# A change to a kernel

A Trainium2 kernel in raw Bass for eight cores. Each change is traced through the code before it is run; then its result is given, and at the end why.

## The inputs

The reference program's inputs, by name, type and shape, before any split over the cores:

~~~text
L0_attn_x: float32 [4, 1024, 128]
L0_attn_Wq: float32 [6, 128, 128]
L0_attn_bq: float32 [6, 128]
L0_attn_Wk: float32 [6, 128, 128]
L0_attn_bk: float32 [6, 128]
L0_attn_Wv: float32 [6, 128, 128]
L0_attn_bv: float32 [6, 128]
L0_attn_Wo: float32 [6, 128, 128]
L0_attn_bo: float32 [6, 128]
L0_attn_omega: float32 [6, 8, 8]
L0_attn_g1: float32 [6, 128]
L0_attn_be1: float32 [6, 128]
L0_attn_W1: float32 [6, 128, 512]
L0_attn_bf1: float32 [6, 512]
L0_attn_W2: float32 [6, 512, 128]
L0_attn_bf2: float32 [6, 128]
L0_attn_g2: float32 [6, 128]
L0_attn_be2: float32 [6, 128]
L0_ffn_qweights: int32 [6, 128, 128]
L0_ffn_scales: float32 [6, 128, 8]
L0_ffn_biases: float32 [6, 128]
L0_ffn_lora_a: float32 [6, 32, 128]
L0_ffn_lora_b: float32 [6, 128, 32]
L0_ffn_ln_gamma: float32 [3, 128]
L0_ffn_ln_beta: float32 [3, 128]
~~~

## The kernel

This version passes the check below. Parts that the changes do not touch are left out, as marked.

~~~python
import concourse.bass as bass
from concourse import mybir
from contextlib import ExitStack
F32 = mybir.dt.float32
F32R = mybir.dt.float32r
I32 = mybir.dt.int32
ACT = mybir.ActivationFunctionType
ALU = mybir.AluOpType
CORES = 8
LAYERS, HEADS, D, FF, DH, M2 = 6, 16, 128, 512, 8, 8
SEQUENCES, LENGTH = 4, 1024
CH = 128
HALF = CH // 2
CPT = 2
TOK = CPT * CH
NBLK = LENGTH // TOK
OWN = NBLK // 2
TASKS = LAYERS * NBLK
PREFIX = range(TASKS - NBLK, TASKS - OWN)
HT_ = HEADS // 2
SLOT = 16
DEN = 8
FT = FF // 128
QBLK = 3
NW = 2 * QBLK
# ... lines 26 to 29 left out
S_X = float(DH) ** -0.25
# ... lines 31 to 33 left out
ITERATIONS = range(-1, TASKS)
STEADY = [("LK", 0, (1,)), ("VP", 0, (3,)), ("XD", 3, (6,)), ("T", 1, (7,)), ("W1b", 2, (4,)), ("SC0", 0, (0, 1, 2, 3)),
# ... lines 36 to 44 left out
START_BANK, TABLES_BANK = 2, 5
# ... lines 46 to 57 left out
def prior(t, back=1):
# ... lines 59 to 66 left out
def count_fills():
    found, held_before, n, held = {}, {}, {}, {}
    order = [(step, it - lag) for it in ITERATIONS for step, lag, _ in STEADY if runs(step, it - lag)]
# ... lines 70 to 80 left out
NORMS = [("in", p) for p in range(NBLK)] + [
    (what, p) for what in ("attn", "x1", *(f"q{k}" for k in range(QBLK)), "h") for p in range(OWN)]
NORM = {what: n for n, what in enumerate(NORMS)}
CENTRED = {NORM[what, p]: n + 1 for n, (what, p) in enumerate((w, p) for w, p in NORMS if w in ("attn", "h"))}
# ... lines 85 to 102 stand in the diff
    def sem(name):
        return ctx.enter_context(nc.semaphore(name))
    with ctx:
        XI = sb("x_in_tok", [128, NBLK, CPT, D])
# ... lines 107 to 133 stand in the diff
        QB = sb("q_bias_row", [1, NW, D])
        QBS = sb("q_bias_sum", [1, D])
        QBC = sb("q_bias_first_two", [128, 1])
        GATE = sb("prefix_gate", [128, 1])
        IDN = sb("identity", [128, 128])
# ... lines 139 to 141 left out
        PARM = sb("head_parity", [128, 2])
        PB = sb("other_head_bias", [128, 2])
        NHALF = sb("minus_half", [128, CPT])
        OMR = sb("omega_rows", [DH, LAYERS, M2])
# ... lines 146 to 181 left out
        NMV = sb("norm_mean_var", [128, NBUF, CPT, 2])
        NVE = sb("norm_var_eps", [128, NBUF, CPT])
# ... lines 184 to 193 stand in the diff
        P = ctx.enter_context(nc.psum_tensor("banks", [128, 8, 512], F32))
        def rows(table, l):
            return table[:, l, :].unsqueeze(1).to_broadcast([128, CPT, D])
        def half(step, t, i=0):
            return P[:, banks_of(step, t)[0], TOK * i:TOK * i + TOK]
        def chunks(step, t):
            return half(step, t).rearrange("p (s e) -> p s e", s=CPT)
        def whole(step, t):
            return P[:, banks_of(step, t)[0], :]
        def attn_bank(s):
            return P[:, ATTN_BANK + s, 0:TOK].rearrange("p (f i) -> p f i", f=2)
        def by_chunk(ap):
# ... lines 206 to 213 stand in the diff
            return P[0:32, 1 + w // 4, D * (w % 4):D * (w % 4) + D]
        def weight_bank(w):
            return P[:, 3 if w < 4 else 1, D * (w % 4):D * (w % 4) + D]
        def q_half(what, p):
            bank, i = what
            return P[:, 4 * p + bank, TOK * i:TOK * i + TOK]
# ... lines 220 to 239 stand in the diff
        wf_hi = sem("w_1_hi_ready"); wf_lo = sem("w_1_lo_ready")
        dq_step = sem("dequantised"); lb_full = sem("lora_b_full"); lb_ready = sem("lora_b_ready")
# ... lines 242 to 252 left out
        kv_masked = sem("chunk_state_ready"); state_0 = sem("state_first_ready"); state_1 = sem("state_second_ready")
# ... lines 254 to 261 left out
        hf_ready = [sem(f"h_feat_ready_{p}") for p in range(OWN)]
        l1_full = [sem(f"first_product_full_{p}") for p in range(OWN)]
# ... lines 264 to 271 stand in the diff
            wait(eng, drained[banks_of(step, t)[0]], FILL[step, t])
        def claim(eng, step, t, which=slice(None)):
            for bank, held in list(zip(banks_of(step, t), HELD_BEFORE[step, t]))[which]:
                if held is not None and held[0] in ("SC0", "SC1"):
                    eng.wait_ge(scores_masked, 4 * nth(held[1]) - (3 if held[0] == "SC0" else 1) + bank // 2)
                elif held is not None and held[0] == "AV":
                    eng.wait_ge(o_copied, nth(held[1]))
                elif held is not None:
                    emptied(eng, *held)
        def attended(eng, t):
            if full_task(t):
                eng.wait_ge(av_done, nth(t))
        def column(name, n):
            return COL[:, COLUMNS[name] + n:COLUMNS[name] + n + 1]
        def v_pair(buf, s, t, g):
            heads = VP[:, buf, s, HT_ * t:HT_ * t + HT_, :].rearrange("p (a b) (q c) -> p a (b q) c", b=2, c=SLOT)
            return heads[:, g, 0::3, :]
# ... lines 289 to 352 stand in the diff
                    ins.then_inc(filled[banks_of(step, t)[0]], 1)
                def keep_warm(n, bank=WARM_BANK):
                    for _ in range(n):
                        nc.tensor.matmul(P[:, bank, 0:CH], IDN[:, :], IDN[:, :], start=True, stop=True)
                def scores(t, f):
# ... lines 358 to 361 left out
                    first, second = slice(0, HALF), slice(HALF, CH)
# ... lines 363 to 379 left out
                def attend(t):
# ... lines 381 to 384 left out
                    pe.wait_ge(state_0, t + 1)
# ... lines 386 to 396 left out
                    for f in range(2):
                        for par in range(2):
                            for s in range(CPT):
                                at = 0 if s else 2 * CH
# ... lines 401 to 418 left out
                def key_values(t):
                    claim(pe, "KV", t)
                    emptied(pe, "KT", t)
                    if t == 0:
                        pe.wait_ge(consts, ALL_CONSTS)
                        pe.wait_ge(col_ready, 1)
# ... lines 425 to 461 left out
                def attention_by_token(t):
                    claim(pe, "T", t)
                    pe.wait_ge(o_copied, nth(t))
                    for s in range(CPT):
                        for f in range(2):
                            at = CH * (2 * s + f)
                            ins = nc.tensor.transpose(whole("T", t)[:, at:at + CH], OS[:, s, f, :], IDN[:, :])
                    fill("T", t, ins)
                def keys_by_token(t):
                    claim(pe, "KT", t)
                    emptied(pe, "LK", t)
                    for s in range(CPT):
                        for f in range(2):
                            at = CH * (2 * s + f)
                            ins = nc.tensor.transpose(whole("KT", t)[:, at:at + CH], PK[:, t % 2, f, CH * s:CH * s + CH],
                                                      IDN[:, :])
                    fill("KT", t, ins)
                def attention_by_feature(t):
                    emptied(pe, "T", t)
# ... lines 481 to 487 stand in the diff
                    transposes(t, "HT", N1[:, t % 2])
                def first_product(t, step, tiles):
# ... lines 490 to 493 left out
                    for i, f in enumerate(tiles):
                        for n, (w, h) in enumerate(((WFH, HFH), (WFH, HFL), (WFL, HFH))):
                            ins = nc.tensor.matmul(half(step, t, i), w[:, l % 2, 128 * f:128 * f + 128], h[:, buf, :],
                                                   start=(n == 0), stop=(n == 2))
                    fill(step, t, ins)
# ... lines 499 to 505 stand in the diff
                        for f in range(FT):
                            ins = nc.tensor.matmul(chunks("W2", t)[:, s, :], Y[:, t % 2, f, CH * s:CH * s + CH],
                                                   WD[:, l, f, :], start=(f == 0), stop=(f == FT - 1))
                    fill("W2", t, ins)
                def x_by_feature(t):
# ... lines 511 to 513 left out
                    else:
# ... lines 515 to 521 stand in the diff
                    pe.wait_ge(om_in, 16)
                    pe.wait_ge(rep_ready, 1)
# ... lines 524 to 533 stand in the diff
                        logits(it, "LK", 1)
                        values(it)
                    if feeds(it - 3):
# ... lines 537 to 542 stand in the diff
                        first_product(it - 2, "W1b", (2, 3))
# ... lines 544 to 565 left out
                    if full_task(it - 1):
# ... lines 567 to 576 stand in the diff
                def lora_weights(first, last):
                    pe.wait_ge(dq_step, 2)
                    pe.wait_ge(lb_ready, 1)
                    for w in range(first, last):
                        nc.tensor.matmul(weight_bank(w), QW[:, w, :], IDN[:, :], start=True, stop=False)
# ... lines 582 to 601 left out
                def add_row(what, row, p):
                    first = what[1] == 0 or what == SUM
# ... lines 604 to 641 left out
                def end():
# ... lines 643 to 657 left out
                    pe.wait_ge(qb_in, 16)
# ... lines 659 to 699 left out
                    for p in range(OWN):
                        add_second(QBLK - 1, p)
                pe.wait_ge(consts, IDENTITY)
                keep_warm(WARM_UP)
                for it in ITERATIONS:
                    layers(it)
# ... lines 706 to 718 stand in the diff
                def lines_squares(t, step, n):
                    full(act, step, t)
                    if n == 0:
                        if prior(t) is not None:
                            full(act, "LQ", prior(t))
                    elif t > 0:
                        full(act, "LK", t - 1)
                    if t == 0:
                        act.wait_ge(bias_done, 1)
# ... lines 728 to 754 left out
                def keys_by_token(t):
# ... lines 756 to 759 left out
                    if t == 0:
                        act.wait_ge(gate_in, 16)
                    drain("KT", t, nc.scalar.activation(KTK[:, t % 2].rearrange("p s f i -> p (s f i)"), whole("KT", t),
                                                        ACT.Identity, scale=scale))
                def attn_copy(t):
# ... lines 765 to 767 left out
                    nc.scalar.activation(OS[:, :].rearrange("p s f i -> p s (f i)"), P[:, ATTN_BANK:ATTN_BANK + CPT, 0:TOK],
                                         ACT.Copy).then_inc(o_copied, 1)
                def attention_features(t):
# ... lines 771 to 773 left out
                    drain("AT", t, nc.scalar.activation(by_chunk(AF[:, :]), chunks("AT", t), ACT.Copy))
                def x_features(t):
                    full(act, "XD", t)
                    to, hi = by_chunk(XT[:, t % NBLK, :]), by_chunk(XH[:, t % 2, :])
                    if t in INPUTS:
                        nc.scalar.activation(hi, chunks("XD", t), ACT.Copy)
                        drain("XD", t, nc.scalar.activation(to, chunks("XD", t), ACT.Copy))
# ... lines 781 to 791 left out
                def hidden_layer(t, step, tiles):
                    full(act, step, t)
                    if prior(t, 2) is not None:
                        full(act, "W2", prior(t, 2))
                    for i, f in enumerate(tiles):
# ... lines 797 to 805 stand in the diff
                        ins = nc.scalar.activation(LBT[:, w[0]:w[-1] + 1, :].rearrange("p w d -> p (w d)"),
                                                   P[0:32, 1 + n, 0:D * len(w)], ACT.Copy)
                    ins.then_inc(lb_ready, 1)
                def lora_weights(n):
                    w = range(0, 4) if n == 0 else range(4, NW)
                    act.wait_ge(we_full, n + 1)
                    nc.scalar.activation(WE[:, w[0]:w[-1] + 1, :].rearrange("p w d -> p (w d)"),
                                         P[:, 1 if n else 3, 0:D * len(w)], ACT.Copy).then_inc(we_ready, 1)
                def second_weight_rows():
                    act.wait_ge(wr_full, 1)
                    nc.scalar.activation(WR[:, :, :].rearrange("p w d -> p (w d)"),
                                         P[:, WEIGHT_ROWS_BANK, 0:D * (QBLK - 1)], ACT.Copy).then_inc(wr_ready, 1)
                def folded_weights():
                    act.wait_ge(wm_full, 1)
                    nc.scalar.activation(WM[:, :, :].rearrange("p w d -> p (w d)"),
                                         P[:, FOLDED_BANK, 0:D * (QBLK - 1)], ACT.Copy).then_inc(wm_ready, 1)
                def layers(it):
# ... lines 823 to 844 left out
                    if full_task(it - 1):
# ... lines 846 to 860 stand in the diff
                def h_by_features(p):
                    act.wait_ge(ht_full[p], 1)
                    nc.scalar.activation(HF[:, 0, p, :], q_half(H_T, p), ACT.Copy).then_inc(hf_ready[p], 1)
# ... lines 864 to 868 left out
                def gelu(k, p):
                    act.wait_ge(gt_full[p], k + 1)
                    nc.scalar.activation(GF[:, k % 2, p, :], q_half(G_T, p), ACT.Gelu, bias=column("ln_b", k),
                                         scale=column("ln_g", k)).then_inc(gelu_done[p], 1)
# ... lines 873 to 899 left out
            def _(dve):
                nc.vector.memset(VP[:, :, :, :, :], 0.0).then_inc(zeroed, 1)
                def statistics(n, src):
                    for s in range(CPT):
                        nc.vector.bn_stats(NST[:, s, :], src[:, s, :]).then_inc(n_stats, 1)
# ... lines 905 to 917 left out
                def omega_by_head():
                    dve.wait_ge(consts, HEAD_ROWS)
                    dve.wait_ge(om_full, 1)
                    nc.vector.tensor_tensor(om[0:64, :, :, 0, :],
                                            omega_bank().unsqueeze(2).to_broadcast([64, LAYERS, HT_, M2]),
                                            HM8[0:64, :].unsqueeze(1).unsqueeze(3).to_broadcast([64, LAYERS, HT_, M2]),
                                            ALU.mult).then_inc(om_step, 1)
                def logit_weights():
# ... lines 926 to 928 left out
                    nc.vector.tensor_scalar(OM[64:128, :, :].rearrange("p l (h c) -> p l h c", h=HT_),
                                            HM8[64:128, :].unsqueeze(1).unsqueeze(3)
                                            .to_broadcast([64, LAYERS, HT_, 2 * M2]),
                                            -0.5, None, ALU.mult).then_inc(om_step, 1)
                def parities():
                    dve.wait_ge(consts, HEAD_BLOCKS)
                    heads = BDM[:, :].rearrange("p (g a c) -> p a g c", a=2, c=SLOT)[:, :, :, 0]
                    nc.vector.tensor_reduce(PARM[:, :], heads, mybir.AxisListType.X, ALU.add).then_inc(par_ready, 1)
# ... lines 937 to 945 stand in the diff
                    attended(dve, t - 2)
                    dve.wait_ge(scores_full, 4 * (nth(t) - 1) + 2 * f + pair + 1)
                    banks = slice(2 * pair, 2 * pair + 2)
                    nc.vector.tensor_tensor(SM[:, t % 2, f, banks, :], P[:, banks, 0:3 * CH],
                                            MASK[:, :, :].rearrange("p a i -> p (a i)").unsqueeze(1)
                                            .to_broadcast([128, 2, 3 * CH]), ALU.mult).then_inc(scores_masked, 1)
                def divide(t):
# ... lines 953 to 955 left out
                    nc.vector.tensor_scalar(DN[:, 0, :], o[:, :, DEN], DEN_EPS, None, ALU.add).then_inc(den_step, 1)
# ... lines 957 to 961 left out
                    nc.vector.tensor_tensor(AK[:, :, :].rearrange("p s (h d) -> p (s h) d", d=DH), o[:, :, 0:DH],
                                            DN[:, 1, :].unsqueeze(2).to_broadcast([128, CPT * HEADS, DH]),
                                            ALU.mult).then_inc(drained[banks_of("T", t)[0]], 1)
                def statistics_1(t):
# ... lines 966 to 972 left out
                    nc.vector.tensor_scalar(VE1[:, buf, :], MV1[:, buf, :, 1], LN_EPS, None, ALU.add).then_inc(var_1, 1)
                def statistics_2(t):
# ... lines 975 to 981 left out
                    nc.vector.tensor_scalar(VE2[:, buf, :], MV2[:, buf, :, 1], LN_EPS, None, ALU.add).then_inc(var_2, 1)
# ... lines 983 to 1000 left out
                def add_state(t):
                    full(dve, "KV", t)
                    buf = t % 2
                    own = PARM[:, :].unsqueeze(1).unsqueeze(3).to_broadcast([128, 2 * CPT, 2, SLOT])
# ... lines 1005 to 1010 left out
                    if t % NBLK == 0:
                        nc.vector.tensor_copy(SF[:, buf, 0], KVM[:, 0]).then_inc(state_0, 1)
                    else:
                        nc.vector.tensor_tensor(SF[:, buf, 0], SF[:, 1 - buf, 1], KVM[:, 0], ALU.add).then_inc(state_0, 1)
                    dve.wait_ge(state_0, t + 1)
                    attended(dve, t - 1)
# ... lines 1017 to 1023 stand in the diff
                    if t >= 2:
                        full(dve, "KV", t - 2)
                    for s in range(CPT):
# ... lines 1027 to 1033 stand in the diff
                    dve.wait_ge(xk_ready, fed(t - NBLK))
                    nc.vector.tensor_tensor(R1[:, t % 2], chunks("WO", t), XK[:, t % NBLK], ALU.add) \
                        .then_inc(drained[banks_of("WO", t)[0]], 1)
                    emptied(dve, "WO", t)
                    statistics_1(t)
                def feed_forward_sum(t):
                    full(dve, "W2", t)
                    dve.wait_ge(h1b_ready, nth(t))
                    nc.vector.tensor_tensor(R2[:, t % 2], chunks("W2", t), H1B[:, t % 2], ALU.add) \
                        .then_inc(drained[banks_of("W2", t)[0]], 1)
                    emptied(dve, "W2", t)
                    statistics_2(t)
                def h1_lo(t):
                    emptied(dve, "HT", t)
# ... lines 1048 to 1058 stand in the diff
                    v = QW[:, :, :].rearrange("p w (g c) -> p w g c", c=16)
                    nc.vector.tensor_tensor(v, v, QSC[:, :, :].unsqueeze(3).to_broadcast([128, NW, 8, 16]), ALU.mult) \
                        .then_inc(dq_step, 1)
                def layers(it):
# ... lines 1063 to 1086 left out
                    if it == O1 - 1:
                        second_biases()
# ... lines 1089 to 1095 stand in the diff
                    ins.then_inc(gain_out, 1)
                def output_bias(p):
                    t = TASKS - OWN + p
# ... lines 1099 to 1123 left out
                def input_statistics(p):
                    dve.wait_ge(n_out, NORM["attn", p] + 1)
# ... lines 1126 to 1133 left out
                def second_biases():
                    nc.vector.tensor_tensor(QBC[:, :], column("qb", 1), column("qb", 3), ALU.add).then_inc(qbc_ready, 1)
                    dve.wait_ge(qb_in, 16)
                    nc.vector.tensor_tensor(QBS[:, :], QB[:, 1, :], QB[:, 3, :], ALU.add).then_inc(qbs_step, 1)
                    dve.wait_ge(qbs_step, 1)
                    nc.vector.tensor_tensor(QBS[:, :], QBS[:, :], QB[:, 5, :], ALU.add).then_inc(qbs_ready, 1)
# ... lines 1140 to 1177 left out
                        output(p)
                dve.wait_ge(consts, IDENTITY)
# ... lines 1180 to 1186 stand in the diff
                other_head_bias()
                for it in ITERATIONS:
                    layers(it)
                end()
            @block.gpsimd
            def _(pool):
                def select(t, op, pattern, base, mult, fill, n):
                    pool.wait_ge(consts, n)
                    pool.affine_select(out=t, in_=t, compare_op=op, fill=fill, base=base, pattern=pattern,
                                       channel_multiplier=mult).then_inc(consts, 1)
# ... lines 1197 to 1200 left out
                def weights_qk_lo(l):
                    pool.wait_ge(wq_hi, l + 1)
                    nc.gpsimd.tensor_tensor(WQL[:, l % 2, :], WQK[:, l, :], WQH[:, l % 2, :].bitcast(F32), ALU.subtract) \
                        .then_inc(wq_lo, 1)
                def weights_1_lo(l):
                    pool.wait_ge(wf_hi, l + 1)
                    nc.gpsimd.tensor_tensor(WFL[:, l % 2, :], WF[:, l, :], WFH[:, l % 2, :].bitcast(F32), ALU.subtract) \
                        .then_inc(wf_lo, 1)
# ... lines 1209 to 1211 left out
                def layer_rstd_2(t):
                    pool.wait_ge(var_2, nth(t))
# ... lines 1214 to 1220 stand in the diff
                    pool.wait_ge(norm_2, n)
                    own = XK[:, t % NBLK]
                    nc.gpsimd.tensor_tensor(own, N2[:, t % 2], rows(G2, l), ALU.mult).then_inc(gain_2, 1)
                    pool.wait_ge(gain_2, n)
                    nc.gpsimd.tensor_tensor(own, own, rows(BE2, l), ALU.add).then_inc(xk_ready, 1)
# ... lines 1226 to 1229 left out
                def h1_tokens(t):
# ... lines 1231 to 1234 left out
                    nc.gpsimd.tensor_tensor(H1B[:, buf], N1[:, buf], rows(G1, l), ALU.mult).then_inc(gain_1, 1)
                    pool.wait_ge(gain_1, n)
                    nc.gpsimd.tensor_tensor(H1B[:, buf], H1B[:, buf], rows(BE1, l), ALU.add).then_inc(h1b_ready, 1)
                def layers(it):
# ... lines 1239 to 1252 left out
                    if it == 0:
                        weights_1_lo(0)
                        h1_table(0)
                    elif it > 0 and (it + 1) % NBLK == 0 and l < LAYERS:
# ... lines 1257 to 1267 stand in the diff
                    h1_tokens(O1)
                    rstd(NORM["attn", 0])
                    layer_rstd_2(O1)
# ... lines 1271 to 1281 stand in the diff
                pool.memset(NHALF[:, :], -0.5).then_inc(consts, 1)
                select(IDN[:, :], ALU.not_equal, [[-1, 128]], 0, 1, 1.0, 2)
# ... lines 1284 to 1304 left out
                            pool.memset(VP[:, buf, s, par::2, SLOT * par + DEN], 1.0).then_inc(consts, 1)
# ... lines 1306 to 1331 stand in the diff
~~~

## The check

Each version is built for the chip and then run in the instruction-level simulator with its race detector on. The run must end, and the outputs must be finite and agree with the reference within bounds. A version can fail by a data race, a semaphore race, a deadlock, NaN or inf, wrong values, a read of memory that it has not written, or a refusal by the build. The simulator fills memory that was never written with NaN and refuses most reads of bytes that still belong to an earlier tile. The race detector takes semaphore waits and drains, with what follows from them, as order. Queue order serves between TensorE's matmuls and transposes, except in the row-tile case below; on another engine it does not order a compute instruction's write after an earlier compute instruction's read, whatever the distance. It also counts as data races, when nothing orders them, two engines on one PSUM bank and 32-partition quadrant, reads included; two matmuls from different row tiles of one tiling mode into one bank and quadrant; and two Pool instructions in which different Q7 cores both read or both write the same 16 partitions, the cores being counted from each operand's start partition. A wait on an engine's compute instruction covers its earlier compute instructions. Most reads of SBUF or PSUM bytes last written under another tensor's name are refused, padding included.

## Change 1, to the kernel above

~~~diff
--- before.py
+++ after.py
@@ -85,18 +85,18 @@
 NBUF = 4
 COLUMNS, at = {}, 0
 for name, n in (("g1", LAYERS), ("be1", LAYERS), ("g2", LAYERS), ("be2", LAYERS), ("bf1", LAYERS * FT),
-                ("ln_g", QBLK), ("ln_b", QBLK), ("qb", NW)):
+                ("ln_g", QBLK), ("ln_b", QBLK), ("qb", NW), ("bq", LAYERS), ("bk", LAYERS)):
     COLUMNS[name] = at
     at += n
 NCOL = at
 IDENTITY, HEAD_ROWS, HEAD_BLOCKS, CAUSAL = 3, 8, 12, 14
 ALL_CONSTS = CAUSAL + 2 * CPT * 2
-ROWS_HERE = 16 * 6
+ROWS = ("bv", "bv", "bo", "g1", "be1", "bf2", "g2", "be2")
+EARLY_ROWS = 3
 def wait(eng, sem, value):
     if value > 0:
         eng.wait_ge(sem, value)
-def sandwich(nc, gate, x, Wq, bq, Wk, bk, Wv, bv, Wo, bo, omega, g1, be1, W1, bf1, W2, bf2, g2, be2,
-             qw, qscale, qbias, lora_a, lora_b, ln_g, ln_b, out):
+def sandwich(nc, gate, x, w_attn, w_ffn, layer_rows, tables, omega, q_int, q_scales_b, lora_a, q_bias, out):
     ctx = ExitStack()
     def sb(name, shape, dt=F32):
         return ctx.enter_context(nc.sbuf_tensor(name, shape, dt))
@@ -107,27 +107,17 @@
         XK = sb("x_tok", [128, NBLK, CPT, D])
         XT = sb("x_feat", [128, NBLK, TOK])
         X1 = sb("x1_tok", [128, OWN, CPT, D])
-        WQK = sb("w_qk", [128, LAYERS, 2 * D])
+        WA = sb("w_attn", [128, LAYERS, 4 * D])
         WQH = sb("w_qk_hi", [128, 2, 2 * D], F32R)
         WQL = sb("w_qk_lo", [128, 2, 2 * D], F32R)
         OM = sb("w_logits", [128, LAYERS, D])
         TABLES = sb("tables_by_row", [NCOL, D])
         COL = sb("tables_by_feature", [128, NCOL])
-        BQKR = sb("b_qk_by_row", [2 * LAYERS, D])
         BQK = sb("b_qk", [128, 2 * LAYERS])
-        WV = sb("w_v", [128, LAYERS, D])
-        WO = sb("w_o", [128, LAYERS, D])
-        WF = sb("w_1", [128, LAYERS, FF])
+        WFD = sb("w_ffn", [128, LAYERS, 2, FF])
         WFH = sb("w_1_hi", [128, 2, FF], F32R)
         WFL = sb("w_1_lo", [128, 2, FF], F32R)
-        WD = sb("w_2", [128, LAYERS, FT, D])
-        BV = sb("bv_rows", [128, LAYERS, D])
-        BO = sb("bo_rows", [128, LAYERS, D])
-        G1 = sb("g1_rows", [128, LAYERS, D])
-        BE1 = sb("be1_rows", [128, LAYERS, D])
-        BF2 = sb("bf2_rows", [128, LAYERS, D])
-        G2 = sb("g2_rows", [128, LAYERS, D])
-        BE2 = sb("be2_rows", [128, LAYERS, D])
+        LROWS = sb("layer_rows", [128, LAYERS, len(ROWS), D])
         WE = sb("w_eff", [128, NW, D])
         WR = sb("w_eff_rows", [128, QBLK - 1, D])
         WM = sb("w_eff_folded", [128, QBLK - 1, D])
@@ -184,10 +174,16 @@
         NRS = sb("norm_rstd", [128, NBUF, CPT])
         QI = sb("q_int", [128, NW, D], I32)
         QW = sb("q_weights", [128, NW, D])
-        QSC = sb("q_scales", [128, NW, 8])
+        QSB = sb("q_scales_lora_b", [128, NW * (8 + 32)])
         LA = sb("lora_a", [32, NW, D])
-        LB = sb("lora_b", [128, NW, 32])
         LBT = sb("lora_b_by_rank", [32, NW, D])
+        WQK, WV, WO = WA[:, :, 0:2 * D], WA[:, :, 2 * D:3 * D], WA[:, :, 3 * D:4 * D]
+        WF = WFD[:, :, 0, :]
+        WD = WFD[:, :, 1, :].rearrange("p l (t d) -> p l t d", t=FT)
+        BV = LROWS[:, :, 0:CPT, :]
+        BO, G1, BE1, BF2, G2, BE2 = (LROWS[:, :, ROWS.index(name), :] for name in ("bo", "g1", "be1", "bf2", "g2", "be2"))
+        QSC = QSB[:, 0:NW * 8].rearrange("p (w g) -> p w g", w=NW)
+        LB = QSB[:, NW * 8:NW * (8 + 32)].rearrange("p (w r) -> p w r", w=NW)
         HF = XN[:, :, :, :].rearrange("p (b q) s f -> p b q (s f)", q=OWN)
         RQ, NQ = KTK[:, 0], KTK[:, 1]
         GF = QS[:, :, :].rearrange("p (b q) i -> p b q i", q=OWN)
@@ -206,8 +202,6 @@
             return ap.rearrange("p (s e) -> p s e", s=CPT)
         def omega_bank():
             return P[0:HT_ * DH, START_BANK, 0:LAYERS * M2].rearrange("p (l m) -> p l m", l=LAYERS)
-        def bias_bank():
-            return P[:, START_BANK, HALF:HALF + 2 * LAYERS]
         def tables_bank():
             return P[:, TABLES_BANK, 0:NCOL]
         def rank_bank(w):
@@ -220,20 +214,18 @@
         H_T, SUM, G_T = (0, 0), (0, 1), (2, 0)
         L_1 = [((1, 3)[k % 2], k // 2) for k in range(QBLK)]
         x_in = [sem(f"x_in_{p}") for p in range(NBLK)]
-        om_in = sem("omega_in"); tables_in = sem("tables_in"); bqk_in = sem("b_qk_in"); gate_in = sem("gate_in")
-        wqk_in = [sem(f"w_qk_in_{n}") for n in ("first", "rest")]
-        wv_in = [sem(f"w_v_in_{n}") for n in ("first", "rest")]
-        wo_in = [sem(f"w_o_in_{n}") for n in ("first", "rest")]
-        wf_in = [sem(f"w_1_in_{n}") for n in ("first", "rest")]
-        wd_in = [sem(f"w_2_in_{n}") for n in ("first", "rest")]
-        bv_in = [sem(f"bv_rows_in_{n}") for n in ("first", "rest")]
-        bo_in = sem("bo_row_in_first"); rows_in = [sem(f"rows_in_{n}") for n in ("first", "rest")]
+        om_in = sem("omega_in"); tables_in = sem("tables_in"); gate_in = sem("gate_in")
+        qk_in = [sem(f"w_attn_in_{l}") for l in range(LAYERS)]
+        vo_in = [sem("w_vo_in_first")] + qk_in[1:]
+        ffn_in = [sem(f"w_ffn_in_{l}") for l in range(LAYERS)]
+        rows_in = [sem(f"rows_in_{l}") for l in range(LAYERS)]
+        bvo_in = [sem("bv_bo_rows_in_first")] + rows_in[1:]
         q_in = sem("q_in"); qb_in = sem("q_bias_in")
         stored = sem("stored")
         consts = sem("consts"); par_ready = sem("head_parity_ready"); zeroed = sem("values_zeroed")
         pb_ready = sem("other_head_bias_ready")
         rep_ready = sem("repeat_rows_ready"); om_full = sem("omega_repeated"); om_step = sem("logit_weights_step")
-        bqk_full = sem("b_qk_by_feature"); bias_done = sem("b_qk_scaled")
+        bias_done = sem("b_qk_scaled")
         tables_t = sem("tables_transposed"); col_ready = sem("tables_ready")
         bo_added = sem("be2_bo_ready"); bf2_added = sem("be1_bf2_ready")
         wq_hi = sem("w_qk_hi_ready"); wq_lo = sem("w_qk_lo_ready")
@@ -264,8 +256,8 @@
         gt_full = [sem(f"normed_feat_full_{p}") for p in range(OWN)]
         gelu_done = [sem(f"gelu_ready_{p}") for p in range(OWN)]
         sum_full = [sem(f"sum_full_{p}") for p in range(OWN)]
-        def weights_here(eng, arrived, l, parts=1):
-            eng.wait_ge(arrived[min(l, 1)], 16 * parts)
+        def weights_here(eng, arrived, l):
+            eng.wait_ge(arrived[l], 16)
         def full(eng, step, t):
             wait(eng, filled[banks_of(step, t)[0]], FILL[step, t])
         def emptied(eng, step, t):
@@ -289,64 +281,34 @@
         with nc.Block() as block:
             @block.sync
             def _(sp):
-                quarters = x.rearrange("(p q i) f -> p i q f", q=2 * CPT, i=HALF)
-                out_quarters = out.rearrange("(p q i) f -> p i q f", q=2 * CPT, i=HALF)
                 def tokens(p):
-                    sp.dma_start(XI[0:HALF, p], quarters[p, :, 0::3]).then_inc(x_in[p], 16)
-                    sp.dma_start(XI[HALF:CH, p], quarters[p, :, 1:3]).then_inc(x_in[p], 16)
-                def weights(dst, src, arrived, l):
-                    layers = slice(0, 1) if l == 0 else slice(1, LAYERS)
-                    sp.dma_start(dst[:, layers], src[layers].rearrange("l d e -> d l e")).then_inc(arrived[l], 16)
-                def second_weights(l):
-                    layers = slice(0, 1) if l == 0 else slice(1, LAYERS)
-                    for f in range(FT):
-                        sp.dma_start(WD[:, layers, f, :], W2[layers, 128 * f:128 * f + 128, :]
-                                     .rearrange("l f d -> f l d")).then_inc(wd_in[l], 16)
-                def row(dst, src, arrived, l):
-                    layers = slice(0, 1) if l == 0 else slice(1, LAYERS)
-                    sp.dma_start(dst[:, layers], src[layers].partition_broadcast(128)).then_inc(arrived, 16)
+                    sp.dma_start(XI[:, p], x[p]).then_inc(x_in[p], 16)
+                def after_state(t):
+                    sp.wait_ge(state_0, t + 1)
                 tokens(0)
-                weights(WQK[:, :, 0:D], Wq, wqk_in, 0)
-                weights(WQK[:, :, D:2 * D], Wk, wqk_in, 0)
-                for n, src in enumerate((bq, bk)):
-                    sp.dma_start(BQKR[LAYERS * n:LAYERS * n + LAYERS, :], src).then_inc(bqk_in, 16)
+                sp.dma_start(WA[:, 0, 0:2 * D], w_attn[0, :, 0:2 * D]).then_inc(qk_in[0], 16)
                 tokens(1)
-                weights(WV, Wv, wv_in, 0)
-                row(BV, bv, bv_in[0], 0)
                 for p in range(2, NBLK):
                     tokens(p)
-                for table, src in (("g1", g1), ("be1", be1), ("g2", g2), ("be2", be2),
-                                   ("bf1", bf1.rearrange("l (t f) -> (l t) f", t=FT)), ("ln_g", ln_g), ("ln_b", ln_b),
-                                   ("qb", qbias)):
-                    at = COLUMNS[table]
-                    sp.dma_start(TABLES[at:at + src.shape[0], :], src).then_inc(tables_in, 16)
-                row(BO, bo, bo_in, 0)
-                weights(WO, Wo, wo_in, 0)
-                weights(WF, W1, wf_in, 0)
-                for table, src in ((G1, g1), (BE1, be1), (BF2, bf2)):
-                    row(table, src, rows_in[0], 0)
-                second_weights(0)
-                for table, src in ((G2, g2), (BE2, be2)):
-                    row(table, src, rows_in[0], 0)
-                for table, src in ((BO, bo), (G1, g1), (BE1, be1), (BF2, bf2), (G2, g2), (BE2, be2)):
-                    row(table, src, rows_in[1], 1)
-                row(BV, bv, bv_in[1], 1)
-                weights(WQK[:, :, 0:D], Wq, wqk_in, 1)
-                weights(WQK[:, :, D:2 * D], Wk, wqk_in, 1)
-                weights(WV, Wv, wv_in, 1)
-                weights(WO, Wo, wo_in, 1)
-                weights(WF, W1, wf_in, 1)
-                second_weights(1)
-                sp.dma_start(QI[:, :, :], qw.rearrange("w o d -> o w d")).then_inc(q_in, 16)
-                sp.dma_start(QSC[:, :, :], qscale.rearrange("w o g -> o w g")).then_inc(q_in, 16)
-                sp.dma_start(LA[:, :, :], lora_a.rearrange("w r d -> r w d")).then_inc(q_in, 16)
-                sp.dma_start(LB[:, :, :], lora_b.rearrange("w o r -> o w r")).then_inc(q_in, 16)
-                sp.dma_start(QB[:, :, :], qbias.unsqueeze(0)).then_inc(qb_in, 16)
+                sp.dma_start(LROWS[:, 0, EARLY_ROWS:], layer_rows[0, EARLY_ROWS:].partition_broadcast(128)) \
+                    .then_inc(rows_in[0], 16)
+                sp.dma_start(WFD[:, 0], w_ffn[0]).then_inc(ffn_in[0], 16)
+                for l in range(1, LAYERS):
+                    after_state(NBLK * l - 4)
+                    sp.dma_start(WA[:, l], w_attn[l]).then_inc(qk_in[l], 16)
+                    after_state(NBLK * l - 3)
+                    sp.dma_start(LROWS[:, l], layer_rows[l].partition_broadcast(128)).then_inc(rows_in[l], 16)
+                    after_state(NBLK * l - 2)
+                    sp.dma_start(WFD[:, l], w_ffn[l]).then_inc(ffn_in[l], 16)
+                after_state(TASKS - 5)
+                sp.dma_start(QI[:, :, :], q_int).then_inc(q_in, 16)
+                sp.dma_start(QSB[:, :], q_scales_b).then_inc(q_in, 16)
+                sp.dma_start(LA[:, :, :], lora_a).then_inc(q_in, 16)
+                sp.dma_start(QB[:, :, :], q_bias).then_inc(qb_in, 16)
                 for p in range(OWN):
                     sp.wait_ge(n_out, NORM["h", p] + 1)
-                    sp.dma_start(out_quarters[p, :, 0::3], XK[0:HALF, OWN + p]).then_inc(stored, 16)
-                    sp.dma_start(out_quarters[p, :, 1:3], XK[HALF:CH, OWN + p]).then_inc(stored, 16)
-                sp.wait_ge(stored, 2 * 16 * OWN)
+                    sp.dma_start(out[p], XK[:, OWN + p]).then_inc(stored, 16)
+                sp.wait_ge(stored, 16 * OWN)
             @block.tensor
             def _(pe):
                 def fill(step, t, ins):
@@ -481,7 +443,7 @@
                     transposes(t, "AT", AK)
                 def out_projection(t):
                     emptied(pe, "AT", t)
-                    weights_here(pe, wo_in, t // NBLK)
+                    weights_here(pe, vo_in, t // NBLK)
                     by_token(t, "WO", AF, WO[:, t // NBLK, :])
                 def h1_by_feature(t):
                     pe.wait_ge(norm_1, nth(t))
@@ -499,7 +461,7 @@
                 def second_product(t):
                     l = t // NBLK
                     claim(pe, "W2", t)
-                    weights_here(pe, wd_in, l, FT)
+                    weights_here(pe, ffn_in, l)
                     emptied(pe, "W1a", t)
                     emptied(pe, "W1b", t)
                     for s in range(CPT):
@@ -515,7 +477,7 @@
                         pe.wait_ge(norm_2, nth(t))
                         transposes(t, "XD", N2[:, t % 2])
                 def values(t):
-                    weights_here(pe, wv_in, t // NBLK)
+                    weights_here(pe, vo_in, t // NBLK)
                     emptied(pe, "XD", t - NBLK)
                     by_token(t, "VP", XT[:, t % NBLK], WV[:, t // NBLK, :])
                 def logit_tables():
@@ -524,10 +486,8 @@
                     nc.tensor.matmul(omega_bank().rearrange("p l m -> p (l m)"),
                                      REP[:, :, :].rearrange("p h d -> p (h d)"),
                                      OMR[:, :, :].rearrange("p l m -> p (l m)"), start=True, stop=True).then_inc(om_full, 1)
-                    pe.wait_ge(bqk_in, 16 * 2)
-                    nc.tensor.transpose(bias_bank(), BQKR[:, :], IDN[0:2 * LAYERS, 0:2 * LAYERS]).then_inc(bqk_full, 1)
                 def feature_tables():
-                    pe.wait_ge(tables_in, 16 * 8)
+                    pe.wait_ge(tables_in, 16)
                     nc.tensor.transpose(tables_bank(), TABLES[:, :], IDN[0:NCOL, 0:NCOL]).then_inc(tables_t, 1)
                 def layers(it):
                     if any_task(it):
@@ -537,6 +497,7 @@
                         x_by_feature(it - 3)
                     if it == -1:
                         logit_tables()
+                        feature_tables()
                     if full_task(it - 1):
                         attention_by_token(it - 1)
                     if full_task(it - 2):
@@ -567,10 +528,8 @@
                         h1_by_feature(it - 1)
                     if full_task(it):
                         attend(it)
-                    if it == -1:
-                        feature_tables()
                 def lora_b_by_rank():
-                    pe.wait_ge(q_in, 64)
+                    pe.wait_ge(q_in, 48)
                     for w in range(NW):
                         ins = nc.tensor.transpose(rank_bank(w), LB[:, w, :], IDN[:, :])
                     ins.then_inc(lb_full, 1)
@@ -706,13 +665,17 @@
                 end()
             @block.scalar
             def _(act):
-                act.dma_start(OMR[:, :, :], omega.rearrange("l d m -> d l m")).then_inc(om_in, 16)
+                act.dma_start(OMR[:, :, :], omega).then_inc(om_in, 16)
+                act.dma_start(TABLES[:, :], tables).then_inc(tables_in, 16)
+                act.dma_start(WA[:, 0, 2 * D:], w_attn[0, :, 2 * D:]).then_inc(vo_in[0], 16)
+                act.dma_start(LROWS[:, 0, 0:EARLY_ROWS], layer_rows[0, 0:EARLY_ROWS].partition_broadcast(128)) \
+                    .then_inc(bvo_in[0], 16)
                 act.dma_start(GATE[:, :], gate).then_inc(gate_in, 16)
                 def weights_qk(l):
-                    weights_here(act, wqk_in, l, 2)
+                    weights_here(act, qk_in, l)
                     nc.scalar.activation(WQH[:, l % 2, :], WQK[:, l, :], ACT.Copy).then_inc(wq_hi, 1)
                 def weights_1(l):
-                    weights_here(act, wf_in, l)
+                    weights_here(act, ffn_in, l)
                     nc.scalar.activation(WFH[:, l % 2, :], WF[:, l, :], ACT.Copy).then_inc(wf_hi, 1)
                 def drain(step, t, ins):
                     ins.then_inc(drained[banks_of(step, t)[0]], 1)
@@ -797,9 +760,6 @@
                         ins = nc.scalar.activation(Y[:, t % 2, f, :], half(step, t, i), ACT.Relu,
                                                    bias=column("bf1", t // NBLK * FT + f))
                     drain(step, t, ins)
-                def feature_tables():
-                    act.wait_ge(tables_t, 1)
-                    nc.scalar.activation(COL[:, :], tables_bank(), ACT.Copy).then_inc(col_ready, 1)
                 def lora_b_by_rank():
                     act.wait_ge(lb_full, 1)
                     for n, w in enumerate((range(0, 4), range(4, NW))):
@@ -846,15 +806,13 @@
                         h1_features(it - 1)
                     if full_task(it + 1):
                         phi_q(it + 1)
-                    if it == -1:
-                        feature_tables()
                     if it == 0:
                         weights_1(0)
-                    l = (it + 1) // NBLK + 1
+                    l = it // NBLK + 1
                     if it >= 0 and l < LAYERS:
-                        if (it + 1) % NBLK == 2:
+                        if it % NBLK == 2:
                             weights_qk(l)
-                        if (it + 1) % NBLK == 3:
+                        if it % NBLK == 3:
                             weights_1(l)
                     if it == O1:
                         nc.scalar.activation(GELU[:, :], COL[:, 0:1], ACT.Gelu)
@@ -937,9 +895,11 @@
                 def other_head_bias():
                     dve.wait_ge(par_ready, 1)
                     nc.vector.tensor_scalar(PB[:, :], PARM[:, :], -1.0, -OTHER_HEAD, ALU.add, ALU.mult).then_inc(pb_ready, 1)
-                def scaled_biases():
-                    dve.wait_ge(bqk_full, 1)
-                    nc.vector.tensor_scalar(BQK[:, :], bias_bank(), S_X, None, ALU.mult).then_inc(bias_done, 1)
+                def feature_tables():
+                    dve.wait_ge(tables_t, 1)
+                    nc.vector.tensor_scalar(BQK[:, :], tables_bank()[:, COLUMNS["bq"]:], S_X, None, ALU.mult) \
+                        .then_inc(bias_done, 1)
+                    nc.vector.tensor_copy(COL[:, :], tables_bank()).then_inc(col_ready, 1)
                 def mask(t, f, pair):
                     if t == 0:
                         dve.wait_ge(consts, CAUSAL)
@@ -1017,7 +977,7 @@
                     nc.vector.tensor_tensor(SF[:, buf, 1], SF[:, buf, 0], KVM[:, 1], ALU.add).then_inc(state_1, 1)
                 def values(t):
                     full(dve, "VP", t)
-                    dve.wait_ge(bv_in[min(t // NBLK, 1)], 16)
+                    dve.wait_ge(bvo_in[t // NBLK], 16)
                     if t == 0:
                         dve.wait_ge(zeroed, 1)
                     attended(dve, t - 2)
@@ -1027,7 +987,7 @@
                         dst = VP[:, t % 2, s].rearrange("p (a b) (q c) -> p a (b q) c", b=2, c=SLOT)
                         ins = nc.vector.tensor_tensor(
                             dst[:, :, 0::3, 0:DH], chunks("VP", t)[:, s, :].rearrange("p (a b d) -> p a b d", b=2, d=DH),
-                            BV[:, t // NBLK, :].rearrange("p (a b d) -> p a b d", b=2, d=DH), ALU.add)
+                            BV[:, t // NBLK, s, :].rearrange("p (a b d) -> p a b d", b=2, d=DH), ALU.add)
                     ins.then_inc(drained[banks_of("VP", t)[0]], 1)
                 def attention_sum(t):
                     full(dve, "WO", t)
@@ -1048,11 +1008,11 @@
                     nc.vector.tensor_tensor(HFL[:, t % 2, :], HF1[:, :], HFH[:, t % 2, :].bitcast(F32), ALU.subtract) \
                         .then_inc(hf_lo, 1)
                 def input_normalised(p):
-                    dve.wait_ge(x_in[p], 32)
+                    dve.wait_ge(x_in[p], 16)
                     statistics(NORM["in", p], XI[:, p])
                     normalise(NORM["in", p], XN[:, p], XI[:, p])
                 def dequantise():
-                    dve.wait_ge(q_in, 64)
+                    dve.wait_ge(q_in, 48)
                     nc.vector.tensor_scalar(QW[:, :, :], QI[:, :, :], 1.0 / 7.5, -1.0, ALU.mult, ALU.add) \
                         .then_inc(dq_step, 1)
                     dve.wait_ge(dq_step, 1)
@@ -1089,7 +1049,7 @@
                         dequantise()
                 def output_gain(p):
                     t = TASKS - OWN + p
-                    dve.wait_ge(rows_in[1], ROWS_HERE)
+                    dve.wait_ge(rows_in[LAYERS - 1], 16)
                     for s in range(CPT):
                         ins = nc.vector.scalar_tensor_tensor(RQ[:, p, s, :], R2[:, t % 2, s, :], MV2[:, t % 2, s, 0:1],
                                                              G2[:, LAYERS - 1, :], ALU.subtract, ALU.mult)
@@ -1180,7 +1140,7 @@
                 nc.vector.tensor_copy(REP[:, :, :], IDN[0:DH, 0:DH].unsqueeze(1).to_broadcast([DH, HT_, DH])) \
                     .then_inc(rep_ready, 1)
                 input_normalised(0)
-                scaled_biases()
+                feature_tables()
                 omega_by_head()
                 logit_weights()
                 parities()
@@ -1214,7 +1174,7 @@
                     nc.gpsimd.tensor_tensor(RS2[:, t % 2, :], VE2[:, t % 2, :], NHALF[:, :], ALU.pow).then_inc(rstd_2, 1)
                 def input_tokens(p):
                     pool.wait_ge(n_out, NORM["in", p] + 1)
-                    pool.wait_ge(bo_in, 16)
+                    pool.wait_ge(bvo_in[0], 16)
                     nc.gpsimd.tensor_tensor(XK[:, p], XN[:, p], rows(BO, 0), ALU.add).then_inc(xk_ready, 1)
                 def x_tokens(t):
                     l, n = t // NBLK, nth(t)
@@ -1257,11 +1217,12 @@
                         h1_table(l)
                     if it >= 0 and it % NBLK == 2 and it // NBLK + 1 < LAYERS:
                         x_table(it // NBLK)
-                    if it >= 0 and l + 1 < LAYERS:
-                        if (it + 1) % NBLK == 2:
-                            weights_qk_lo(l + 1)
-                        if (it + 1) % NBLK == 3:
-                            weights_1_lo(l + 1)
+                    after = it // NBLK + 1
+                    if it >= 0 and after < LAYERS:
+                        if it % NBLK == 2:
+                            weights_qk_lo(after)
+                        if it % NBLK == 3:
+                            weights_1_lo(after)
                 def end():
                     layer_rstd_1(O1)
                     layer_rstd_2(O0)
@@ -1271,11 +1232,12 @@
                     for n in range(NORM["attn", 1], len(NORMS)):
                         rstd(n)
                 def h1_table(l):
-                    pool.wait_ge(rows_in[min(l, 1)], 16 * (5 if l == 0 else 6))
+                    pool.wait_ge(rows_in[l], 16)
                     nc.gpsimd.tensor_tensor(BE1[:, l, :], BE1[:, l, :], BF2[:, l, :], ALU.add).then_inc(bf2_added, 1)
                     pool.wait_ge(bf2_added, l + 1)
                 def x_table(l):
-                    pool.wait_ge(rows_in[1], ROWS_HERE)
+                    pool.wait_ge(bvo_in[l + 1], 16)
+                    pool.wait_ge(rows_in[l], 16)
                     nc.gpsimd.tensor_tensor(BE2[:, l, :], BE2[:, l, :], BO[:, l + 1, :], ALU.add).then_inc(bo_added, 1)
                     pool.wait_ge(bo_added, l + 1)
                 pool.memset(IDN[:, :], 0.0).then_inc(consts, 1)
@@ -1306,26 +1268,45 @@
                 for it in ITERATIONS:
                     layers(it)
                 end()
-SHARED = ["Wq", "bq", "Wk", "bk", "Wv", "bv", "Wo", "bo", "omega", "g1", "be1", "W1", "bf1", "W2", "bf2", "g2", "be2"]
-NAMES = [f"L0_attn_{n}" for n in SHARED] + [f"L0_ffn_{n}" for n in
-         ("qweights", "scales", "biases", "lora_a", "lora_b", "ln_gamma", "ln_beta")]
+def laid_out(inputs):
+    import numpy as np
+    attn = {name[len("L0_attn_"):]: np.asarray(a) for name, a in inputs.items() if name.startswith("L0_attn_")}
+    ffn = {name[len("L0_ffn_"):]: np.asarray(a) for name, a in inputs.items() if name.startswith("L0_ffn_")}
+    by_column = {"bf1": attn["bf1"].reshape(LAYERS * FT, D), "ln_g": ffn["ln_gamma"], "ln_b": ffn["ln_beta"],
+                 "qb": ffn["biases"]}
+    turned = {name: ffn[name].transpose(1, 0, 2).reshape(ffn[name].shape[1], -1) for name in
+              ("qweights", "scales", "lora_a", "lora_b")}
+    packed = {
+        "w_attn": np.concatenate([attn[name] for name in ("Wq", "Wk", "Wv", "Wo")], 2),
+        "w_ffn": np.stack([attn["W1"], attn["W2"].reshape(LAYERS, FT, 128, D).transpose(0, 2, 1, 3).reshape(LAYERS, 128, FF)], 2),
+        "layer_rows": np.stack([attn[name] for name in ROWS], 1),
+        "tables": np.concatenate([by_column[name] if name in by_column else attn[name] for name in COLUMNS]),
+        "omega": attn["omega"].transpose(1, 0, 2),
+        "q_int": turned["qweights"],
+        "q_scales_b": np.concatenate([turned["scales"], turned["lora_b"]], 1),
+        "lora_a": turned["lora_a"],
+        "q_bias": ffn["biases"].reshape(1, NW, D),
+    }
+    return {f"packed_{name}": np.ascontiguousarray(a) for name, a in packed.items()}
 def kernel(**inputs):
     import numpy as np
     import concourse.bacc as bacc
     from concourse.bass_utils import run_bass_kernel_spmd
     x = np.asarray(inputs["L0_attn_x"])
     own = LENGTH // 2
-    shared = {name: np.ascontiguousarray(inputs[name]) for name in NAMES}
+    shared = laid_out(inputs)
+    order = np.arange(LENGTH).reshape(NBLK, 2 * CPT, HALF)[:, [[0, 3], [1, 2]]].transpose(0, 1, 3, 2).reshape(NBLK, CH, CPT)
     maps = []
     for core in range(CORES):
         seq, late = divmod(core, 2)
         tokens = x[seq] if late else np.concatenate([x[seq, :own], x[seq, :own]])
-        maps.append({"x": np.ascontiguousarray(tokens), "gate": np.full((128, 1), late, np.float32), **shared})
+        maps.append({"x": np.ascontiguousarray(tokens[order].reshape(NBLK, CH, CPT * D)), "gate": np.full((128, 1), late, np.float32), **shared})
     nc = bacc.Bacc("TRN2", target_bir_lowering=False, num_devices=1)
     args = [nc.dram_tensor(name, maps[0][name].shape, mybir.dt.from_np(maps[0][name].dtype), kind="ExternalInput").ap()
-            for name in ["gate", "x"] + NAMES]
-    out = nc.dram_tensor("out", (own, D), F32, kind="ExternalOutput").ap()
+            for name in ["gate", "x", *shared]]
+    out = nc.dram_tensor("out", (OWN, CH, CPT * D), F32, kind="ExternalOutput").ap()
     sandwich(nc, *args, out)
     res = run_bass_kernel_spmd(nc, maps, core_ids=list(range(CORES)))
-    halves = [res.results[core]["out"] for core in range(CORES)]
+    back = np.argsort(order[:OWN].reshape(-1))
+    halves = [res.results[core]["out"].reshape(own, D)[back] for core in range(CORES)]
     return np.stack([np.concatenate(halves[2 * s:2 * s + 2]) for s in range(SEQUENCES)])
~~~

### Trace

1. The hunks in order.
- Constants: `COLUMNS` gains `bq` and `bk`; `ROWS` and `EARLY_ROWS = 3` appear; the signature takes packed tensors.
- SBUF: `WA`, `WFD`, `LROWS`, `QSB` replace separate tables; old names become views; `BQKR` goes.
- `bias_bank` goes. Load semaphores become one per layer. `weights_here` waits 16.
- SP: one DMA per table and layer, gated by `state_0`.
- PE: waits renamed; bias transpose gone; `feature_tables` moves up in trip -1.
- ACT: four more DMAs at its head; `weights_qk` and `weights_1` move one trip later; the `COL` copy leaves.
- DVE: `feature_tables` writes `BQK` and `COL`; waits for x, q, bv and rows change.
- Pool: waits and lo-part trips change.
- Host: `laid_out`, token order, output order.

2. Sizes. `NCOL` = 4·6 + 24 + 3 + 3 + 6 + 6 + 6 = 72, formerly 60. `TABLES` is [72, 128], filled by one DMA from `packed_tables`, concatenated in `COLUMNS` order. `bq` starts at 60, so `tables_bank()[:, COLUMNS["bq"]:]` is 12 columns, matching `BQK` [128, 12]: bq then bk, as `BQKR` had them. The transpose has 72 input partitions, identity [72, 72] and output [128, 72], 288 bytes of one bank. SBUF grows by an eighth row table (3072 bytes) and 48 bytes of `COL`, less 512 for `BQKR`; the total cannot be formed from the printed lines.

3. Do the views name the right data? `w_attn` joins Wq, Wk, Wv, Wo on the last axis: columns 0–255, 256–383 and 384–511 match the `WQK`, `WV`, `WO` slices. W2 goes to [L, 4, 128, D], then [L, 128, 4, D], so `WD[f, l, t, d]` = W2[l, 128t+f, d], as the old DMA gave. The stack on axis 2 gives [L, 128, 2, 512], matching `WFD`. `q_scales_b` is 48 + 192 = 240 columns, matching `QSC` and `LB`. The views stay under the name of the tensor the DMA wrote.

4. Are all rows loaded before use? ACT's DMA brings rows 0–2 (bv, bv, bo) of layer 0 on `bvo_in[0]`; SP brings 3–7 on `rows_in[0]`. `input_tokens` waits `bvo_in[0]`; `h1_table(0)` waits `rows_in[0]`. `x_table(l)` waits both `bvo_in[l + 1]`, which is `rows_in[l+1]` and covers `BO[l+1]`, and `rows_in[l]`. `values` reads `BV[:, l, s]` after `bvo_in[l]`; both copies are bv. `WV` and `WO` of layer 0 come under `vo_in[0]`, later layers under `qk_in[l]`, whose DMA covers all 512 columns.

5. Can increments mix? Each of `qk_in[l]`, `ffn_in[l]`, `rows_in[l]`, `vo_in[0]`, `bvo_in[0]`, `x_in[p]` and `tables_in` gets exactly one DMA of 16 and is waited at 16. `q_in` gets QI, QSB, LA, 48 in all, and both printed waits are 48. `stored` gets two, 32 = `16 * OWN`. The Trainium skill's DMA page says only the full count means that the data landed, and its warning is about two DMAs sharing a semaphore; `q_in` is shared but waited only at its whole total.

6. Can SP's new `state_0` waits close a cycle? NBLK is 4. For layer l, WA needs state 4l-4, the rows 4l-3, WFD 4l-2. Consumers: `weights_qk(l)` on ACT at `it % 4 == 2`, `l = it // 4 + 1`, so trip 4l-2; `weights_1(l)` at 4l-1; `h1_table(l)` at 4l-1; `x_table(l-1)` at 4l-2. `attend(it)` runs in trip it and waits `state_0, t + 1`, so state t belongs to trip t at the latest. First layer: WA waits state 0, used at trip 2; rows state 1, used at 2; WFD state 2, used at 3. Middle, l = 3: states 8, 9, 10, trips 10, 10, 11. Last, l = 5: 16, 17, 18, trips 18, 18, 19.
Does state 4l-3 need Pool work placed after `x_table` in trip 4l-2? Its x comes through `x_by_feature(it - 3)` in trip 4l-4, so Pool's `norm_2` part for it lies earlier. No cycle. The q DMAs wait state 19, below the last task 23; the trip of `dequantise` is `O1 - 1`, in the tail.

7. Are split weights late? `phi_q(it + 1)` shows queries one trip ahead, so layer l first needs `WQH` in trip 4l-1. ACT writes it at 4l-2 and Pool's `weights_qk_lo` runs at 4l-2, with `after` the same l. `WFH` of layer l is ready at 4l-1, before `first_product` for task 4l, which follows that task's attention. Overwrite: slot l%2 held layer l-2, whose last W1b (task 4l-5, lag 2) is in trip 4l-3; the overwrite is at 4l-1, one trip later than before. The existing drain waits precede it still.

8. Bank 5. PE now fills it just after `logit_tables`, waiting `tables_in`. DVE waits `tables_t`, reads it twice, then increments `col_ready`. Could PE write bank 5 under DVE's reads? `key_values(0)` waits `col_ready, 1`, and its increment sits on the second read, covering the first. A bank-5 fill between the new place and the old place in trip -1 would be exposed; the STEADY table's rest is left out, so only the printed order can speak. The old transpose had no drain wait before it, so it left no printed protection for an earlier step's result there; no printed step uses bank 5 in that span. XD is bank 6, VP 3, LK 1.

9. `COL` now crosses from DVE to ACT. Does ACT wait? No ACT wait on `col_ready` is printed. PE waits it in `key_values(0)`. The `column` readers on ACT come after attention: for example `hidden_layer` waits `full(act, step, t)`, a PE fill issued after that wait. So write → PE wait → PE fill → ACT wait orders it. `BQK` readers have `act.wait_ge(bias_done, 1)`. DVE's own `QBC` read of `COL` is in the tail, after DVE waits on later PE fills.

10. Start-up order. DVE: REP, `input_normalised(0)`, `feature_tables`. PE trip -1: any input transpose needs input 0 only, then `om_in`, `rep_ready`, `tables_in`. ACT issues both those DMAs at its head, before any wait. No circular wait. Bank 2 keeps only the omega product, with `om_step` unchanged.

11. Operand legality. DVE reads PSUM and writes SBUF, one PSUM input each, fp32. DMAs issue from SP and ACT with no cast. Some pair [128, 2, 128] with [128, 256] (`XI[:, p]` and `x[p]`, QI, LA, the output). Counts and element order agree; whether the builder demands equal ranks the Trainium skill does not say, and this stays the open risk.

12. Token order. `order` [p, h, i, s] with [[0,3],[1,2]]: partition i<64 gets quarters 0 and 3, the rest 1 and 2, as the old slices did. `back` is the inverse permutation of the first 512. The argument order of `sandwich` equals the key order of `packed`.

13. No fault follows from the printed lines. The riskiest new access is ACT's read of `COL` written by DVE, closed by PE's `col_ready` wait in `key_values` and the fills behind it. What remains is the builder's view of DMA ranks and the unseen bank table. The forecast is a pass.

Verdict before the run: it passes the check (chance of passing: 80 in 100).

### Result

The version passed the check. It also gave the right result on a Trainium2 chip.

## Why change 1 passed

A near version deadlocked:

~~~text
DeadlockException: Deadlock detected!
simulate(): machine quiescent with 28 timeline(s) still parked — deadlock:
  core 0 I-111: parked on SemWait { wait: SyncWait { sync_type: semaphore, id: 162, ant_name: Some("norm_out_ready"), wait_mode: sem_ge_imm, wait_value: Some(1), wait_reg: None }, receive_overhead_ns: 29 }
  core 0 I-5434: parked on SemWait { wait: SyncWait { sync_type: semaphore, id: 171, ant_name: Some("bank6_filled"), wait_mode: sem_ge_imm, wait_value: Some(1), wait_reg: None }, receive_overhead_ns: 8 }
[cut]
~~~

From that version to this one:

~~~diff
--- before.py
+++ after.py
@@ -1009,5 +1009,5 @@
                         .then_inc(hf_lo, 1)
                 def input_normalised(p):
-                    dve.wait_ge(x_in[p], 32)
+                    dve.wait_ge(x_in[p], 16)
                     statistics(NORM["in", p], XI[:, p])
                     normalise(NORM["in", p], XN[:, p], XI[:, p])
~~~

The count on `x_in[p]` could most easily have broken. The old `tokens(p)` issued two DMAs, each with `.then_inc(x_in[p], 16)`, 32 in all. The new one issues one, `sp.dma_start(XI[:, p], x[p]).then_inc(x_in[p], 16)`, so the total is 16, and `dve.wait_ge(x_in[p], 16)` is that total. The rule that decides is in the code: a wait above the sum of all increments is never met. The Trainium skill's DMA page adds that only the full count means that all the data landed, so 16 is also not too small.

The near version kept 32. DVE calls `input_normalised(0)` ahead of `feature_tables()` and its layer loop, so it cannot get past that wait, because `x_in[0]` never rises above 16; the printed part of the message does not show that wait. No normalised input then appears. The parked wait on `norm_out_ready` for 1 fits a wait for the first normalised input, as in `pool.wait_ge(n_out, NORM["in", p] + 1)` at p = 0, where the value is 1; the message does not name the engine, and PE's lines before the input transposes are left out. The wait on `bank6_filled` fits `full(act, "XD", t)`, since XD uses bank 6: no input, no transpose, no fill.

The other counts changed in step: `q_in` gets three DMAs and its printed waits are 48; `stored` gets two and is waited at `16 * OWN`, 32.

The trace in hindsight. The forecast was right. Step 5 decided it: it counted one DMA of 16 on `x_in[p]` against a wait of 16, the pair that the near version breaks. Two details are false, though neither bears on the forecast. Step 1 counts four more DMAs at the head of ACT, where the diff adds three (`TABLES`, `WA`, `LROWS`). Step 11 lists QI and LA under [128, 2, 128] with [128, 256], but they are [128, 6, 128] with [128, 768] and [32, 6, 128] with [32, 768]. Step 7's "The existing drain waits precede it still" rests on left-out lines, since `weights_1` prints only `weights_here`; for the reuse of `WFH`, the printed `full(act, step, t)` in `hidden_layer` waits for the fill that last read the slot. Step 6 guesses the `l` of Pool; step 8 rests on the unseen bank table, and step 9 on unseen readers of `COL`. The pass settles the doubt in step 11: the builder takes [128, 2, 128] against [128, 256]. It also shows no bank conflict in the run.

To carry over. When a change merges several DMAs into one, recount the increments on each semaphore and compare the total with every wait on it, on every engine, starting with the waits that stand before the main loop.
